# A change to a kernel

A Trainium2 kernel in raw Bass. Each change is traced through the code before it is run; then its result is given, and at the end why.

## The inputs

The reference program's inputs, by name, type and shape:

~~~text
x: float32 [256, 512]
src: int32 [4352]
dst: int32 [4352]
edge_weight: float32 [4352]
L0_gnn_W: float32 [512, 512]
L0_gnn_b: float32 [512]
L0_mix_W_qkv: float32 [512, 1536]
L0_mix_random_matrix: float32 [64, 32]
L0_mix_W_out: float32 [512, 512]
L0_mix_b_out: float32 [512]
L0_ffn_Wg: float32 [512, 8]
L0_ffn_bg: float32 [8]
L0_ffn_W1: float32 [8, 512, 64]
L0_ffn_b1: float32 [8, 64]
L0_ffn_W2: float32 [8, 64, 512]
L0_ffn_b2: float32 [8, 512]
L1_gnn_weight: float32 [512, 512]
L1_gnn_bias: float32 [512]
L1_mix_w_qkv: float32 [1536, 512]
L1_mix_b_qkv: float32 [1536]
L1_mix_w_proj: float32 [512, 512]
L1_mix_b_proj: float32 [512]
L1_mix_w_feat: float32 [256, 512]
L1_ffn_ln1_g: float32 [512]
L1_ffn_ln1_b: float32 [512]
L1_ffn_Wr: float32 [512, 64]
L1_ffn_codebook: float32 [64, 64]
L1_ffn_W1: float32 [64, 512, 64]
L1_ffn_b1: float32 [64, 64]
L1_ffn_W2: float32 [64, 64, 512]
L1_ffn_b2: float32 [64, 512]
L1_ffn_Ws1: float32 [512, 1024]
L1_ffn_bs1: float32 [1024]
L1_ffn_Ws2: float32 [1024, 512]
L1_ffn_bs2: float32 [512]
L1_ffn_ffln_g: float32 [512]
L1_ffn_ffln_b: float32 [512]
L1_ffn_Wf1: float32 [512, 64]
L1_ffn_bf1: float32 [64]
L1_ffn_Wf2: float32 [64, 512]
L1_ffn_bf2: float32 [512]
~~~

## The kernel

This version passes the check below. Parts that the changes do not touch are left out, as marked.

~~~python
from contextlib import ExitStack
import numpy as np
import concourse.bass as bass
from concourse import mybir
ALU = mybir.AluOpType
ACT = mybir.ActivationFunctionType
F32 = mybir.dt.float32
F32R = mybir.dt.float32r
F16 = mybir.dt.float16
I32 = mybir.dt.int32
U32 = mybir.dt.uint32
P = 128
T = 256
D = 512
NT = T // P
KT = D // P
EDGES = 4352
ET = EDGES // P
# ... lines 19 to 25 left out
SHARED_GROUPS = 2
GROUPS = SHARED_GROUPS + E1 * DFF // D
UNITS = P * DFF // D
LN_EPS = 1e-5
NORM_EPS = 1e-6
DENOM_EPS = 1e-8
TEMP = 0.7
SHARED_SCALE = 0.25
LO_SCALE = 4096.0
VW = D // 2 + 2
ZW = D // 2 + HEADS // 2
HOTS = 8
# ... lines 38 to 44 stand in the diff
V0, GNN0, OUT0, UP0, DOWN0, GNN1, K1, Q1, V1, PROJ1, FFN1 = range(11)
STATIC_AT = K1
def ffn1_blocks():
    order = [("up", 0)]
    for g in range(GROUPS):
        if g + 1 < GROUPS:
            order.append(("up", g + 1))
        order.append(("down", g))
    return order
FFN1_ORDER = ffn1_blocks()
BLOCKS = FFN1 + len(FFN1_ORDER)
STEADY = FFN1_ORDER.index(("up", SHARED_GROUPS))
# ... lines 57 to 61 left out
def raw_index(i):
    return UNSPLIT + i + (1 if i >= STATIC_AT else 0)
RAW_STATIC = UNSPLIT + STATIC_AT
N_RAW = UNSPLIT + BLOCKS + 1
COL_B1_0, COL_LN_G, COL_LN_B, COL_FF_G, COL_FF_B, COL_BK, COL_BQ, COL_B1 = 0, 4, 8, 12, 16, 20, 24, 28
COL_BF1 = COL_B1 + 4 * GROUPS
COLS = COL_BF1 + 1
SM_R, SM_WG = 0, HD
SMALL = HD + KT * E0
ST_FEAT, ST_RF = 0, KT * M1
STATIC = ST_RF + KT * P
ROW_GNN1, ROW_PROJ1 = 0, 1
# ... lines 74 to 80 stand in the diff
SERIES = {
    "bn": LN, "mv": LN, "var": LN, "rstd": LN, "xn": NORMS,
    "turned": NORMS, "hi": CUTS, "lo": CUTS,
    "f": (("q", 1), ("k", 1), ("kv", 2), ("k1", 4), ("q1", 4), ("v1", 2)),
    "done": (("fold", 4), ("q", 1), ("k", 1), ("v", 2), ("g_a", 1), ("kv", 1), ("g_b", 1), ("z", 2),
             ("agg0", 2), ("o", 2),
             ("lg0", 1), ("s", 2), ("k1", 2), ("q1", 2), ("v1", 2), ("ksum1", 1),
             ("kv1", 2), ("p1", 2), ("r", 1), ("lg1", 1)),
}
def series(name):
    stage, _, what = name.rpartition("_")
    before = 0
    for other, times in SERIES.get(what, ()):
        if other == stage:
            return f"all_{what}", before
        before += times
    return name, 0
def nth(name, n):
    return series(name)[1] + n
def last_use(i):
    if i < FFN1:
        return (("v_done", 2), ("g_b_done", 1), ("o_done", 2), ("ffn0_up", 2),
# ... lines 103 to 109 stand in the diff
        sems = {}
        def sem(name):
            name = series(name)[0]
            if name not in sems:
                sems[name] = ctx.enter_context(nc.semaphore(name))
            return sems[name]
        bank = [ctx.enter_context(nc.psum_tensor(f"bank{i}", [P, 512], F32)) for i in range(8)]
        raw = sb("raw", [P, RAWS, 2048])
        w_hi = [sb(f"w_hi{i}", [P, 2048], F32R) for i in range(SLOTS)]
        w_lo = [sb(f"w_lo{i}", [P, 2048], F32R) for i in range(SLOTS)]
        st_hi = sb("static_hi", [P, STATIC], F32R)
        st_lo = sb("static_lo", [P, STATIC], F32R)
# ... lines 122 to 126 left out
        v_hi = sb("v_hi", [P, NT * 2 * VW], F32R)
        v_lo = sb("v_lo", [P, NT * 2 * VW], F32R)
        pr_hi = sb("proj_hi", [P, 1024], F32R)
        pr_lo = sb("proj_lo", [P, 1024], F32R)
        wide_hi = sb("wide_hi", [P, 2048], F32R)
        wide_lo = sb("wide_lo", [P, 2048], F32R)
# ... lines 133 to 136 left out
        fa = sb("fa", [P, 1024])
        fb = sb("fb", [P, 1024])
        adj_hi = sb("adj_hi", [P, 2, 512], F32R)
        adj_lo = sb("adj_lo", [P, 2, 512], F32R)
        sel = sb("sel", [P, (GROUPS - SHARED_GROUPS) * P], F16)
        rows = sb("rows", [P, 3, D])
        colsb = sb("colsb", [P, COLS])
        smr = sb("small_raw", [P, SMALL])
        b2s = sb("b2s", [E1 + 1, D])
        wf2s = sb("wf2s", [P, D])
        cbs = sb("cbs", [64, E1])
        bgs = sb("bgs", [P, E0])
# ... lines 149 to 157 stand in the diff
        ones32 = sb("ones32", [P, 2])
        pcol = sb("pcol", [P, 4])
        mhalf = sb("mhalf", [P, 2])
        warm = sb("warm", [P, 2])
        st = sb("bnst", [P, NT, 6])
        mv = sb("mv", [P, NT, 2])
        ve = sb("ve", [P, NT])
        rstd = sb("rstd", [P, NT])
        ve2 = sb("ve2", [P, NT])
        rstd2 = sb("rstd2", [P, NT])
        nrm = sb("nrm", [P, 2, 8])
        rden = sb("rden", [P, 2, 8])
# ... lines 170 to 181 left out
        deg = sb("deg", [P, NT])
# ... lines 183 to 188 left out
        hots = (adj_hi[:, :, :].rearrange("p a b -> p (a b)"), adj_lo[:, :, :].rearrange("p a b -> p (a b)"),
                st_hi[:, 0:4 * T], st_lo[:, 0:4 * T], w_hi[spare][:, 0:4 * T], w_hi[spare][:, 4 * T:8 * T],
                w_lo[spare][:, 0:4 * T], w_lo[spare][:, 4 * T:8 * T])
        assert len(hots) == HOTS and spare == UP0
        def flat(t):
            return t[:, :, :].rearrange("p a b -> p (a b)")
        def f32(ap):
            return ap.bitcast(F32)
        def tile_of(t, tt):
            return t[:, 0:KT * T].rearrange("p (k t) -> p k t", k=KT)[:, :, tt * P:(tt + 1) * P]
        def tile_of_bank(b):
            return bank[b][:, :].rearrange("p (k t) -> p k t", k=KT)
        def values(t, tt, at=0, to=D // 2):
            return t[:, 2 * tt * VW:2 * (tt + 1) * VW].rearrange("p (m c) -> p m c", m=2)[:, :, at:to]
        def halves(b):
# ... lines 204 to 212 stand in the diff
                if r >= RAWS + UNSPLIT:
                    sp.wait_ge(sem("raw_used"), at(r - RAWS - UNSPLIT + 1, lap, BODY))
                elif r >= RAWS:
                    sp.wait_ge(sem("fold_done"), nth("fold_done", 2 * (r - RAWS) + 2))
                sp.dma_start(raw[:, r % RAWS, :], stream[at(r, lap, BODY)]).then_inc(sem(f"raw_in{r % RAWS}"), 16)
            sp.dma_start(smr[:, :], small).then_inc(sem("small_in"), 16)
            load(0)
            sp.dma_start(bgs[:, :], bg[0, :].partition_broadcast(P)).then_inc(sem("bg_in"), 16)
            load(1)
            sp.dma_start(colsb[:, :], cols).then_inc(sem("cols_in"), 16)
            sp.dma_start(rows[0:2, ROW_V1, :], rows0).then_inc(sem("rows0_in"), 16)
            load(2)
            sp.dma_start(b2s[0:E0, :], b2_0).then_inc(sem("b2_0_in"), 16)
            sp.dma_start(b2s[E1:E1 + 1, :], rows1[3:4, :]).then_inc(sem("shared_in"), 16)
            sp.dma_start(cbs[:, :], codebook).then_inc(sem("codebook_in"), 16)
            sp.dma_start(rows[:, 0:2, :], rows1[0:2, :].partition_broadcast(P)).then_inc(sem("rows1_in"), 16)
            steady = N_RAW - LAPS * BODY
            for r in range(3, steady):
                load(r)
                if r == 10:
                    sp.wait_ge(sem("o_done"), nth("o_done", 2))
                    sp.dma_start(rows[:, ROW_V1, :], rows1[ROW_V1, :].partition_broadcast(P))\
                      .then_inc(sem("v1_row_in"), 16)
                if r == 14:
                    sp.wait_ge(sem("ffn0_out"), 2)
                    sp.dma_start(b2s[0:E1, :], b2_1).then_inc(sem("b2_1_in"), 16)
                    sp.wait_ge(sem("wf2_zero"), 1)
                    sp.dma_start(wf2s[64:P, :], wf2).then_inc(sem("wf2_in"), 16)
                    sp.dma_start(wf2s[0:1, :], rows1[4:5, :]).then_inc(sem("wf2_in"), 16)
            with sp.Fori(0, LAPS) as lap:
                for k in range(BODY):
                    load(steady + k, lap)
            sp.wait_ge(sem("y_done"), 2)
            sp.dma_start(out[0:P, :], xs[:, 0, :]).then_inc(sem("stored"), 16)
            for h in range(2):
                a = slice(h * 256, (h + 1) * 256)
                sp.wait_ge(sem("y_done"), 3 + h)
                sp.dma_start(out[P:2 * P, a], xs[:, 1, a]).then_inc(sem("stored"), 16)
            sp.wait_ge(sem("stored"), 16 * 3)
        @block.gpsimd
        def _(pool):
# ... lines 254 to 271 left out
            rsqrt("ln0")
            def base1():
                pool.wait_ge(sem("rows1_in"), 16)
                for n, row in enumerate((ROW_GNN1, ROW_PROJ1)):
                    for tt in range(NT):
# ... lines 277 to 280 left out
                        pool.tensor_tensor(base[:, tt, :], (base if n else xs)[:, tt, :], rows[:, row, :],
# ... lines 282 to 300 left out
        def _(pe):
# ... lines 302 to 325 left out
            def keep_clock(n, b, operand):
                for _ in range(n):
                    pe.matmul(bank[b][:, :], operand[:, 0:P], operand[:, 0:512], start=True, stop=True)
# ... lines 329 to 344 left out
            def edges(j):
# ... lines 346 to 348 left out
                for h in range(2):
# ... lines 350 to 352 left out
                    ins = pe.matmul(bank[h][:, :], lhs, hot[:, T:3 * T], start=(j == 0), stop=(j == ET - 1))
# ... lines 354 to 356 left out
            def fold(n, m):
# ... lines 358 to 365 left out
            def query(m):
                pe.wait_ge(sem("ln0_lo"), nth("ln0_lo", 2))
                pe.wait_ge(sem("fold_lo"), nth("fold_lo", 2))
                for kt in range(KT):
                    a = slice(kt * 512 + m * P, kt * 512 + (m + 1) * P)
                    b = slice(kt * T, (kt + 1) * T)
                    ins = mm3(bank[2][:, m * T:(m + 1) * T], wide_hi[:, a], wide_lo[:, a], xT_hi[:, b], xT_lo[:, b],
# ... lines 373 to 375 left out
            def key(tt):
                pe.wait_ge(sem("fold_lo"), nth("fold_lo", 4))
                for kt in range(KT):
                    a = slice(kt * T + tt * P, kt * T + (tt + 1) * P)
                    b = slice(kt * 512 + T, kt * 512 + 2 * T)
                    ins = mm3(bank[3][:, tt * T:(tt + 1) * T], xT_hi[:, a], xT_lo[:, a], wide_hi[:, b],
                              wide_lo[:, b], kt == 0, kt == KT - 1)
                if tt == 1:
                    ins.then_inc(sem("k_done"), 1)
            def key_values(m):
                pe.wait_ge(sem("k_lo"), nth("k_lo", 1))
                pe.wait_ge(sem("v_lo"), nth("v_lo", 2))
                pe.wait_ge(sem("value_ones"), NT)
                for tt in range(NT):
                    a = slice(tt * T + m * P, tt * T + (m + 1) * P)
                    b = slice((2 * tt + m) * VW, (2 * tt + m + 1) * VW)
                    ins = mm3(bank[2 + m][:, 0:VW], kf_hi[:, a], kf_lo[:, a], v_hi[:, b], v_lo[:, b],
# ... lines 393 to 399 stand in the diff
                if TURN_AT <= j < TURN_AT + NT:
                    turn("ln0", j - TURN_AT)
                if FOLD_AT <= j < FOLD_AT + 2 * KT:
                    fold((j - FOLD_AT) // KT, (j - FOLD_AT) % KT)
                if j in (QUERY_AT, QUERY_AT + 1):
                    query(j - QUERY_AT)
                if j in (KEY_AT, KEY_AT + 1):
                    key(j - KEY_AT)
                if VALUE_AT <= j < VALUE_AT + NT * KT:
                    tokens_out("v_done", (4, 5), V0, (j - VALUE_AT) // KT, ((j - VALUE_AT) % KT,))
                if GNN_AT <= j < GNN_AT + KT:
# ... lines 411 to 413 left out
            tokens_out("g_b_done", (6, 7), GNN0, 1)
            def aggregate(tag, part, tt, hs=(0, 1)):
                for h in hs:
                    a = slice(part * T + tt * P, part * T + (tt + 1) * P)
                    b = slice(h * D, (h + 1) * D)
                    ins = mm3(bank[tt][:, :], adj_hi[:, h, a], adj_lo[:, h, a], pr_hi[:, b], pr_lo[:, b],
                              h == 0, h == 1)
                    if h == 1:
                        ins.then_inc(sem(tag), 1)
            pe.wait_ge(sem("kv_lo"), nth("kv_lo", 1))
            for tt in range(NT):
                for m in range(2):
                    a = slice(m * T + tt * P, m * T + (tt + 1) * P)
# ... lines 427 to 434 stand in the diff
                    pe.matmul(bank[7][:, 2 * tt:2 * tt + 2], adj_hi[:, h, a], ones[:, 0:2], start=(h == 0), stop=False)
# ... lines 436 to 449 stand in the diff
                    .then_inc(sem("o_done"), 1)
            def spread(tag, g, n, lap=None):
                if g:
                    pe.wait_ge(sem(f"{tag}_act_lo"), at(nth(f"{tag}_act_lo", 2 * g - 2), lap, BODY))
                units = sel[:, n * P:(n + 1) * P] if lap is None else sel[:, bass.ds(lap * (2 * P) + n * P, P)]
                pe.matmul(bank[6 + g % 2][:, 0:T], units, combT16[:, :], start=True, stop=True)\
                  .then_inc(sem(f"{tag}_spread"), 1)
            def up_part(tag, i, g, j, mm):
                for kt in range(KT):
                    a = slice(kt * D + (2 * j + mm) * P, kt * D + (2 * j + mm + 1) * P)
                    b = slice(kt * T, (kt + 1) * T)
# ... lines 461 to 475 left out
            def down_part(i, g, tt, m, first, last=False):
                a = slice((g % 2) * 1024 + m * T + tt * P, (g % 2) * 1024 + m * T + (tt + 1) * P)
                b = slice(m * D, (m + 1) * D)
                return mm3(bank[tt][:, :], wide_hi[:, a], wide_lo[:, a], w_hi[i % SLOTS][:, b],
# ... lines 480 to 511 left out
                    a = slice(kt * T + tt * P, kt * T + (tt + 1) * P)
                    b = slice(SM_WG + kt * E0, SM_WG + (kt + 1) * E0)
                    ins = pe.matmul(bank[4][:, 8 + tt * 8:16 + tt * 8], fb[:, a], smr[:, b], start=(kt == 0),
                                    stop=(kt == KT - 1))
                return ins
            pe.wait_ge(sem("cols_in"), 16)
            pe.wait_ge(sem(f"raw_in{RAW_STATIC % RAWS}"), nth(f"raw_in{RAW_STATIC % RAWS}", 16 * (RAW_STATIC // RAWS + 1)))
            keep_clock(9, 0, adj_hi[:, 0, :])
            turn("ln1", 0)
            for kt in range(KT):
                a = slice(ST_RF + kt * P, ST_RF + (kt + 1) * P)
                ins = pe.matmul(bank[4][:, 0:1], raw[:, RAW_STATIC % RAWS, a], colsb[:, COL_FF_B + kt:COL_FF_B + kt + 1],
# ... lines 524 to 530 stand in the diff
            pe.wait_ge(sem("x1"), 2)
            pe.wait_ge(sem("ln1_hi"), nth("ln1_hi", 2))
            first = [(w_hi[UP0 % SLOTS][:, kt * D:kt * D + P], w_lo[UP0 % SLOTS][:, kt * D:kt * D + P],
                      xT_hi[:, kt * T:(kt + 1) * T], xT_lo[:, kt * T:(kt + 1) * T]) for kt in range(KT)]
            early(bank[2][:, 0:T], first, "b")
            after_low(bank[2][:, 0:T], first, "b", "ln1_lo", 2)
            up_part("ffn0", UP0, 0, 0, 1)
            for tt in range(NT):
                pe.wait_ge(sem("comb0"), tt + 1)
                ins = pe.transpose(bank[5][:, tt * P:(tt + 1) * P], comb[:, tt, :], ident[:, :])
            ins.then_inc(sem("comb0_turned"), 1)
            up_part("ffn0", UP0, 0, 1, 0)
# ... lines 543 to 570 left out
            def features(n, name, b):
                pe.wait_ge(sem(f"{name}_lo"), nth(f"{name}_lo", 2))
                for tt in range(NT):
                    for kt in range(KT):
                        a = slice(n * 1024 + kt * T + tt * P, n * 1024 + kt * T + (tt + 1) * P)
                        f = slice(ST_FEAT + kt * M1, ST_FEAT + (kt + 1) * M1)
                        ins = mm3(bank[b][:, tt * M1:(tt + 1) * M1], wide_hi[:, a], wide_lo[:, a], st_hi[:, f],
# ... lines 578 to 598 left out
            for tt in range(NT):
                a = slice(tt * M1, (tt + 1) * M1)
                pe.matmul(bank[7][:, 0:M1], ones[:, :], kf_hi[:, a], start=(tt == 0), stop=False)
                ins = pe.matmul(bank[7][:, 0:M1], ones[:, :], kf_lo[:, a], start=False, stop=(tt == NT - 1))
            ins.then_inc(sem("ksum1_done"), 1)
            pe.wait_ge(sem("v1_lo"), nth("v1_lo", 2))
            for m in range(2):
# ... lines 606 to 612 left out
                for tt in range(NT):
                    a = slice(tt * M1 + m * P, tt * M1 + (m + 1) * P)
                    b = slice(tt * D, (tt + 1) * D)
                    ins = mm3(bank[(6, 2)[m]][:, :], kf_hi[:, a], kf_lo[:, a], v_hi[:, b], v_lo[:, b], tt == 0,
# ... lines 617 to 632 left out
            for tt in range(NT):
                grouped(bank[2 + tt][:, :], token_parts(v_hi, v_lo, PROJ1, tt), "a", "y1_lo", 2).then_inc(sem("p1_done"), 1)
# ... lines 635 to 639 left out
            for tt in range(NT):
                turn("ln4", tt, True)
                keep_clock((10, 8)[tt], 0, st_hi[:, :])
# ... lines 643 to 672 left out
                          stop=True).then_inc(sem("f2_done"), 1)
            halves_of = ((0, D // 2), (D // 2, D))
            pe.wait_ge(sem("base3"), 1)
            keep_clock(4, 0, st_hi[:, :])
            router_and_f("f1_done", 2, 0, P, "ln5", 1)
            turn("ln5", 1)
            pe.wait_ge(sem("wf2_in"), 32)
            pe.wait_ge(sem("f2_ones"), 1)
            f2(4, 0, *halves_of[0])
            router_and_f("f1_done", 2, P, 2 * P, "ln5", 2)
            f2(3, 0, *halves_of[1])
            f2(5, 1, *halves_of[0])
# ... lines 685 to 692 stand in the diff
                r = raw_index(i)
                act.wait_ge(sem(f"raw_in{r % RAWS}"), at(nth(f"raw_in{r % RAWS}", 16 * (r // RAWS + 1)), lap, 16))
                if i >= SLOTS:
                    event, n = last_use(i - SLOTS)
                    act.wait_ge(sem(event), at(nth(event, n), lap, BODY))
                act.activation(w_hi[i % SLOTS][:, :], raw[:, r % RAWS, :], ACT.Copy).then_inc(sem("hi_cut"), 1)
            def high_static():
                r = RAW_STATIC
                act.wait_ge(sem("static_scaled"), 1)
                act.activation(st_hi[:, :], raw[:, r % RAWS, 0:STATIC], ACT.Copy).then_inc(sem("static_hi_cut"), 1)
            def high(tag, o, i, wait, n, scale=1.0):
                act.wait_ge(sem(wait), nth(wait, n))
                act.activation(o, i, ACT.Copy, scale=scale).then_inc(sem(f"{tag}_hi"), 1)
            def high_turned(tag, o, tt):
                high(tag, tile_of(o, tt), tile_of_bank(6 + tt), f"{tag}_turned", tt + 1)
            def affine_high(tag, g, b, tt):
# ... lines 709 to 714 left out
                high(tag, tile_of(xT_hi, tt), tile_of(fb, tt), f"{tag}_affine", 2 * tt + 2)
            def high_fold(n, h):
                high("fold", folded(wide_hi, n, h), bank[2 + 2 * n + h][:, :].rearrange("p (m c) -> p m c", m=2),
# ... lines 718 to 721 left out
            act.wait_ge(sem("ew_cut"), 2)
            for j in range(ET):
                act.wait_ge(sem("hot_src"), j + 1)
                hot = hots[j % HOTS]
                ins = act.activation(hot[:, 2 * T:3 * T], f32(hot[:, T:2 * T]), ACT.Copy, scale=f32(ew_hi[:, j:j + 1]))
                if j in ACT_LO:
                    ins = act.activation(hot[:, 3 * T:4 * T], f32(hot[:, T:2 * T]), ACT.Copy, scale=ew_lo[:, j:j + 1])
                ins.then_inc(sem("hot_w"), 1)
                if j in (8, 9):
                    high_turned("ln0", xT_hi, j - 8)
                if j in (10, 11, 13, 15):
                    n = (10, 11, 13, 15).index(j)
                    high_fold(n // 2, n % 2)
                if j in (12, 19, 30):
                    high_block((12, 19, 30).index(j))
                if j == 20:
                    elu_exp("q", fa[:, 0:512], fa[:, 512:1024])
                if j == 21:
                    high("q", qf_hi[:, :], fb[:, 0:512], "q_f", 1)
                if j == 22:
                    elu_exp("k", fb[:, 512:1024], xn[:, 0, :])
                if j == 23:
                    high("k", kf_hi[:, :], xn[:, 1, :], "k_f", 1)
# ... lines 745 to 760 stand in the diff
                act.wait_ge(sem("ln1_turned"), nth("ln1_turned", tt + 1))
                act.activation(tile_of(fb, tt), tile_of_bank(6 + tt), ACT.Copy).then_inc(sem("ln1_full"), 1)
                high_turned("ln1", xT_hi, tt)
            for tt in range(NT):
                act.wait_ge(sem("negmax0"), tt + 1)
                act.activation(pe_[:, tt, 0:E0], lg[:, tt, 0:E0], ACT.Exp, bias=wk[:, tt, 0:1],
                               accum_out=wk[:, tt, 1:2]).then_inc(sem("sum0"), 1)
            def hidden(tag, func, g, col, lap=None):
                for j in range(2):
                    act.wait_ge(sem(f"{tag}_up"), at(nth(f"{tag}_up", 2 * g + j + 1), lap, BODY))
                    if g:
                        act.wait_ge(sem(f"{tag}_act_lo"), at(nth(f"{tag}_act_lo", 2 * g - 1 + j), lap, BODY))
# ... lines 773 to 782 left out
            for tt in range(NT):
                high_turned("ln2", xT_hi, tt)
            high_block(8)
            for tt in range(NT):
                high("sup", pr_hi[:, tt * D:(tt + 1) * D], bank[tt][:, :], "s_done", tt + 1)
            for name, n, f, sq in (("k1", 0, fa, flat(xn)), ("q1", 1, fb, fa)):
                for h in range(2):
                    a = slice(h * 512, (h + 1) * 512)
                    high(name, wide_hi[:, n * 1024 + h * 512:n * 1024 + (h + 1) * 512], f[:, a], f"{name}_f",
# ... lines 792 to 804 left out
            high("kp", kf_hi[:, :], fb[:, 512:1024], "kp", 2, M1 ** -0.5)
            high_block(11)
            for tt in range(NT):
                high("v1", v_hi[:, tt * D:(tt + 1) * D], xn[:, tt, :], "v1_f", tt + 1)
# ... lines 809 to 814 left out
            high("qp", qf_hi[:, :], bank[3][:, :], "qp_turned", 1, M1 ** -0.5)
            for m in range(2):
                high("kv1", xT_hi[:, m * D:(m + 1) * D], bank[(6, 2)[m]][:, :], "kv1_done", m + 1)
            for h in range(2):
                high("y1", v_hi[:, h * 512:(h + 1) * 512], bank[4 + h][:, :], "y1_turned", h + 1)
# ... lines 820 to 845 left out
            for tt in range(NT):
                a = slice(tt * P, (tt + 1) * P)
                high_turned("ln5", xT_hi, tt)
# ... lines 849 to 853 left out
        def _(dve):
# ... lines 855 to 865 left out
            def normalize(tag, tile, tt, out):
                dve.wait_ge(sem(f"{tag}_rstd"), nth(f"{tag}_rstd", tt + 1))
                dve.tensor_scalar(out, tile, mv[:, tt, 0:1], rstd[:, tt:tt + 1], ALU.subtract,
                                  ALU.mult).then_inc(sem(f"{tag}_xn"), 1)
            def low(tag, o, i, hi, n=1):
                dve.wait_ge(sem(f"{tag}_hi"), nth(f"{tag}_hi", n))
                dve.tensor_tensor(o, i, f32(hi), ALU.subtract).then_inc(sem(f"{tag}_lo"), 1)
            def low_turned(tag, lo, hi, tt):
                low(tag, tile_of(lo, tt), tile_of_bank(6 + tt), tile_of(hi, tt), tt + 1)
            def low_block(i, lap=None):
                dve.wait_ge(sem("hi_cut"), at(i + 1, lap, BODY))
                dve.tensor_tensor(w_lo[i % SLOTS][:, :], raw[:, raw_index(i) % RAWS, :],
                                  f32(w_hi[i % SLOTS][:, :]), ALU.subtract).then_inc(sem("raw_used"), 1)
            def low_static():
                dve.wait_ge(sem("static_hi_cut"), 1)
                dve.tensor_tensor(st_lo[:, :], raw[:, RAW_STATIC % RAWS, 0:STATIC], f32(st_hi[:, :]),
                                  ALU.subtract).then_inc(sem("raw_used"), 1)
            x_tiles = [xs[:, tt, :] for tt in range(NT)]
            xn_tiles = [xn[:, tt, :] for tt in range(NT)]
            fa_tiles = [fa[:, tt * D:(tt + 1) * D] for tt in range(NT)]
            dve.memset(ones32[:, :], 1.0).then_inc(sem("ones32_made"), 1)
            dve.wait_ge(sem("ones32_made"), 1)
            dve.tensor_copy(ones[:, :], ones32[:, 0:1].to_broadcast([P, P])).then_inc(sem("ones_made"), 1)
            for tt in range(NT):
                dve.tensor_copy(values(v_hi, tt, D // 2, VW), ones32[:, 0:1].unsqueeze(2).to_broadcast([P, 2, 2]))
                dve.tensor_scalar(values(v_lo, tt, D // 2, VW), ones32[:, 0:1].unsqueeze(2).to_broadcast([P, 2, 2]),
                                  0.0, None, ALU.mult).then_inc(sem("value_ones"), 1)
            for q in range(4):
# ... lines 894 to 902 stand in the diff
                if j >= HOTS:
                    dve.wait_ge(sem("hot_used"), j - HOTS + 1)
                dve.tensor_scalar(hots[j % HOTS][:, T:2 * T], iota[:, :], edge_f[:, 0, j:j + 1], None,
                                  ALU.is_equal).then_inc(sem("hot_src"), 1)
            def hot_target(j):
                return dve.tensor_scalar(hots[j % HOTS][:, 0:T], iota[:, :], edge_f[:, 1, j:j + 1], None, ALU.is_equal)
            def hot_rest(j):
                return dve.tensor_scalar(hots[j % HOTS][:, 3 * T:4 * T], iota[:, :], edge_f[:, 0, j:j + 1],
                                         ew_lo[:, j:j + 1], ALU.is_equal, ALU.mult)
            hot_source(0)
# ... lines 913 to 921 stand in the diff
                    folded(wide_hi, n, h), 2 * n + h + 1)
            for j in range(ET):
                if j > 1:
                    hot_source(j)
                ins = hot_target(j) if j else None
                if j not in ACT_LO:
                    ins = hot_rest(j)
                ins.then_inc(sem("hot"), 1)
                if j in (3, 4):
                    stats("ln0", x_tiles[j - 3], j - 3, f"x{j - 3}_in", 16)
                if j in (5, 6):
                    normalize("ln0", x_tiles[j - 5], j - 5, xn_tiles[j - 5])
                if j in (10, 11):
# ... lines 935 to 946 stand in the diff
                    dve.tensor_scalar(pcol[64:P, 2:3], pcol[64:P, 0:1], -64.0, None, ALU.add).then_inc(sem("pmod"), 1)
                    dve.wait_ge(sem("pmod"), 1)
                    dve.tensor_scalar(sel[:, :], sel[:, :], pcol[:, 2:3], pcol[:, 3:4], ALU.is_equal,
                                      ALU.mult).then_inc(sem("sel_made"), 1)
                if j in (14, 22, 31):
                    low_block((14, 22, 31).index(j))
                if j == 20:
                    dve.wait_ge(sem("q_done"), nth("q_done", 1))
                    dve.tensor_scalar(fa[:, 0:512], bank[2][:, :], 0.0, None, ALU.min).then_inc(sem("q_min"), 1)
                if j == 21:
                    dve.wait_ge(sem("q_exp"), 1)
                    dve.scalar_tensor_tensor(out=fb[:, 0:512], in0=bank[2][:, :], scalar=0.0, in1=fa[:, 512:1024],
                                             op0=ALU.max, op1=ALU.add).then_inc(sem("q_f"), 1)
                if j == 22:
                    dve.wait_ge(sem("k_done"), nth("k_done", 1))
                    dve.tensor_scalar(fb[:, 512:1024], bank[3][:, :], 0.0, None, ALU.min).then_inc(sem("k_min"), 1)
                    low("q", qf_lo[:, :], fb[:, 0:512], qf_hi[:, :])
                if j == 23:
                    dve.wait_ge(sem("k_exp"), 1)
                    dve.scalar_tensor_tensor(out=xn[:, 1, :], in0=bank[3][:, :], scalar=0.0, in1=xn[:, 0, :],
                                             op0=ALU.max, op1=ALU.add).then_inc(sem("k_f"), 1)
                if j == 24:
                    low("k", kf_lo[:, :], xn[:, 1, :], kf_hi[:, :])
# ... lines 970 to 975 stand in the diff
            dve.wait_ge(sem("blockmask"), 1)
            dve.wait_ge(sem("q_lo"), nth("q_lo", 1))
            for m in range(2):
                dve.tensor_tensor(fb[:, m * ZW:m * ZW + 256], bank[2 + m][:, 0:256], blockmask[:, :],
                                  ALU.mult).then_inc(sem("kv_f"), 1)
                dve.tensor_tensor(fb[:, m * ZW + 256:(m + 1) * ZW], blockmask[:, 0:256:HD],
                                  bank[2 + m][:, 256:257].to_broadcast([P, 4]), ALU.mult).then_inc(sem("ksums"), 1)
            for h in range(2):
# ... lines 984 to 990 stand in the diff
                    dve.tensor_scalar(nrm[:, tt, 4 * m:4 * m + 4], z_banks[tt][m][:, 256:ZW], NORM_EPS, None,
                                      ALU.add).then_inc(sem("nrm"), 1)
                dve.wait_ge(sem("nrm"), 2 * tt + 2)
                dve.reciprocal(rden[:, tt, :], nrm[:, tt, :]).then_inc(sem("rden"), 1)
                if tt == 1:
                    dve.wait_ge(sem("deg_done"), 1)
                    dve.tensor_copy(deg[:, :], bank[7][:, 0:4:2]).then_inc(sem("deg"), 1)
                dve.wait_ge(sem("rden"), tt + 1)
                for m in range(2):
                    ins = dve.tensor_tensor(xn[:, tt, m * 256:(m + 1) * 256].rearrange("p (h f) -> p h f", h=4),
                                            z_banks[tt][m][:, 0:256].rearrange("p (h f) -> p h f", h=4),
                                            rden[:, tt, 4 * m:4 * m + 4].unsqueeze(2).to_broadcast([P, 4, HD]), ALU.mult)
                ins.then_inc(sem("z_xn"), 1)
            dve.wait_ge(sem("deg"), 1)
            dve.reciprocal(degr[:, :], deg[:, :]).then_inc(sem("degr"), 1)
            for tt in range(NT):
                low_turned("z", v_lo, v_hi, tt)
            dve.wait_ge(sem("degr"), 1)
            for tt in range(NT):
# ... lines 1010 to 1015 stand in the diff
                dve.wait_ge(sem("mixed0"), tt + 1)
                dve.tensor_tensor(xs[:, tt, :], bank[2 + tt][:, :], base[:, tt, :], ALU.add).then_inc(sem("x1"), 1)
                stats("ln1", x_tiles[tt], tt, "x1", tt + 1)
                normalize("ln1", x_tiles[tt], tt, xn_tiles[tt])
            for tt in range(NT):
                dve.wait_ge(sem("ln1_full"), tt + 1)
                low("ln1", tile_of(xT_lo, tt), tile_of(fb, tt), tile_of(xT_hi, tt), tt + 1)
            def select(n, tt, k):
                w = (E0, E1)[n]
                dve.max(top[:, tt, :], lg[:, tt, 0:w]).then_inc(sem(f"top{n}"), 1)
                dve.wait_ge(sem(f"top{n}"), nth(f"top{n}", tt + 1))
# ... lines 1027 to 1030 left out
            def spread_halves(n, b):
# ... lines 1032 to 1036 left out
                dve.scalar_tensor_tensor(out=combT16[64:P, :], in0=b[64:P, 0:T], scalar=LO_SCALE,
                                         in1=combT16[64:P, :], op0=ALU.mult, op1=ALU.subtract)\
# ... lines 1039 to 1058 left out
            def hidden(tag, g, routed, lap=None):
                for j in range(2):
# ... lines 1061 to 1073 left out
                    else:
                        dve.tensor_scalar(wide_hi[:, o], fa[:, a], SHARED_SCALE, None, ALU.mult)\
                           .then_inc(sem(f"{tag}_act_hi"), 1)
                        dve.wait_ge(sem(f"{tag}_act_hi"), nth(f"{tag}_act_hi", 2 * g + j + 1))
                        dve.scalar_tensor_tensor(out=wide_lo[:, o], in0=fa[:, a], scalar=SHARED_SCALE,
                                                 in1=f32(wide_hi[:, o]), op0=ALU.mult, op1=ALU.subtract)\
# ... lines 1080 to 1083 left out
                    dve.tensor_copy(wide_hi[:, o], fb[:, a]).then_inc(sem(f"{tag}_act_hi"), 1)
                    dve.wait_ge(sem(f"{tag}_act_hi"), at(nth(f"{tag}_act_hi", 2 * g + j + 1), lap, BODY))
                    dve.tensor_tensor(wide_lo[:, o], fb[:, a], f32(wide_hi[:, o]), ALU.subtract)\
# ... lines 1087 to 1095 left out
            low_block(5)
# ... lines 1097 to 1105 left out
            low_block(6)
            low_block(7)
            for tt in range(NT):
                low("sup", pr_lo[:, tt * D:(tt + 1) * D], bank[tt][:, :], pr_hi[:, tt * D:(tt + 1) * D], tt + 1)
# ... lines 1110 to 1114 left out
            for name, n, f, sq, col in (("k1", 0, fa, flat(xn), COL_BK), ("q1", 1, fb, fa, COL_BQ)):
# ... lines 1116 to 1121 left out
                for h in range(2):
                    a = slice(h * 512, (h + 1) * 512)
                    o = slice(n * 1024 + h * 512, n * 1024 + (h + 1) * 512)
                    low(name, wide_lo[:, o], f[:, a], wide_hi[:, o], h + 1)
# ... lines 1126 to 1131 left out
                else:
                    low_block(8)
            def low_scaled(tag, lo, i, hi):
                dve.wait_ge(sem(f"{tag}_hi"), nth(f"{tag}_hi", 1))
                dve.scalar_tensor_tensor(out=lo, in0=i, scalar=M1 ** -0.5, in1=f32(hi), op0=ALU.mult,
                                         op1=ALU.subtract).then_inc(sem(f"{tag}_lo"), 1)
            low_scaled("kp", kf_lo[:, :], fb[:, 512:1024], kf_hi[:, :])
            dve.wait_ge(sem("v1_row_in"), 16)
            for tt in range(NT):
                dve.wait_ge(sem("v1_done"), nth("v1_done", tt + 1))
                dve.tensor_tensor(xn[:, tt, :], bank[4 + tt][:, :], rows[:, ROW_V1, :], ALU.add)\
                   .then_inc(sem("v1_f"), 1)
            for tt in range(NT):
                a = slice(tt * D, (tt + 1) * D)
                low("v1", v_lo[:, a], xn[:, tt, :], v_hi[:, a], tt + 1)
            negative_norms(1, "q1")
            low_block(9)
            low_block(10)
            low_scaled("qp", qf_lo[:, :], bank[3][:, :], qf_hi[:, :])
            for m in range(2):
                a = slice(m * D, (m + 1) * D)
                low("kv1", xT_lo[:, a], bank[(6, 2)[m]][:, :], xT_hi[:, a], m + 1)
            dve.wait_ge(sem("ksum1_done"), nth("ksum1_done", 1))
            for tt in range(NT):
                q = fb[:, tt * M1:(tt + 1) * M1]
                dve.tensor_tensor_reduce(q, q, bank[7][:, 0:M1], M1 ** -0.5, DENOM_EPS, ALU.mult, ALU.add,
                                         deg[:, tt:tt + 1]).then_inc(sem("den1"), 1)
            dve.wait_ge(sem("den1"), 2)
            dve.reciprocal(degr[:, :], deg[:, :]).then_inc(sem("denr1"), 1)
            for h in range(2):
                a = slice(h * 512, (h + 1) * 512)
                low("y1", v_lo[:, a], bank[4 + h][:, :], v_hi[:, a], h + 1)
# ... lines 1164 to 1174 left out
            for tt in range(NT):
# ... lines 1176 to 1183 left out
                dve.tensor_scalar(xn[:, tt, :], xs[:, tt, :], mv[:, tt, 0:1], rstd2[:, tt:tt + 1], ALU.subtract,
                                  ALU.mult).then_inc(sem("ln4_xn"), 1)
            affine("ln4", COL_LN_G, COL_LN_B, 1)
            for tt in range(NT):
                low("ln4", tile_of(xT_lo, tt), tile_of(fb, tt), tile_of(xT_hi, tt), tt + 1)
# ... lines 1189 to 1193 left out
            low_block(11)
# ... lines 1195 to 1213 left out
            def ffn1_step(n, lap=None, cut=True):
# ... lines 1215 to 1217 left out
                if cut:
                    low_block(FFN1 + n + SLOTS, lap)
            hidden("ffn1", 0, False)
            low_block(12)
            hidden("ffn1", 1, False)
            spread_halves(1, bank[4])
            low_block(13)
            for n in range(STEADY):
                low_block(FFN1 + n + SLOTS)
# ... lines 1227 to 1249 left out
def blocks_of(m):
    return m.reshape(KT, P, -1).transpose(1, 0, 2).reshape(P, -1)
def interleaved(m):
    e, h, c = m.shape
    return m.reshape(e, h // UNITS, UNITS, c).transpose(1, 0, 2, 3).reshape(e * h, c)
def kernel(**inputs):
    import concourse.bacc as bacc
    from concourse.bass_utils import run_bass_kernel_spmd
    w = {k: np.asarray(v) for k, v in inputs.items()}
# ... lines 1259 to 1271 left out
    static = np.zeros((P, 2048), np.float32)
    static[:, ST_FEAT:ST_RF] = blocks_of(w["L1_mix_w_feat"].T)
    static[:, ST_RF:ST_RF + KT * P] = blocks_of(np.concatenate([w["L1_ffn_Wr"], w["L1_ffn_Wf1"]], 1))
    packed = [blocks_of(b) for b in blocks]
    packed.insert(RAW_STATIC, static)
    cols = np.zeros((P, COLS), np.float32)
    b1_0 = interleaved(w["L0_ffn_b1"][:, :, None])
    b1 = np.concatenate([interleaved(b[:, :, None]) for b in w["L1_ffn_b1"].reshape(-1, D // DFF, DFF)])
    for at, v in ((COL_B1_0, b1_0), (COL_LN_G, w["L1_ffn_ln1_g"]), (COL_LN_B, w["L1_ffn_ln1_b"]),
                  (COL_FF_G, w["L1_ffn_ffln_g"]), (COL_FF_B, w["L1_ffn_ffln_b"]), (COL_BK, w["L1_mix_b_qkv"][0:D]),
                  (COL_BQ, w["L1_mix_b_qkv"][D:2 * D]), (COL_B1, w["L1_ffn_bs1"]), (COL_B1 + 8, b1)):
        v = v.reshape(-1, P).T
        cols[:, at:at + v.shape[1]] = v
    cols[64:P, COL_BF1] = w["L1_ffn_bf1"]
    small = np.zeros((P, SMALL), np.float32)
# ... lines 1287 to 1294 stand in the diff
                           w["L1_ffn_bf2"]]),
        "codebook": w["L1_ffn_codebook"].T, "b2_0": w["L0_ffn_b2"], "b2_1": w["L1_ffn_b2"],
        "wf2": w["L1_ffn_Wf2"],
    }
    arrays = {k: np.ascontiguousarray(v) for k, v in arrays.items()}
    nc = bacc.Bacc("TRN2", target_bir_lowering=False, num_devices=1)
    aps = {k: nc.dram_tensor(k, v.shape, mybir.dt.from_np(v.dtype), kind="ExternalInput").ap()
           for k, v in arrays.items()}
    out = nc.dram_tensor("out", (T, D), F32, kind="ExternalOutput").ap()
    gnn_kernel(nc, out=out, **aps)
    r = run_bass_kernel_spmd(nc, [arrays], core_ids=[0])
    return r.results[0]["out"]
~~~

## The check

Each version is built for the chip and then run in the instruction-level simulator with its race detector on. The run must end, and the outputs must be finite and agree with the reference within bounds. A version can fail by a data race, a semaphore race, a deadlock, NaN or inf, wrong values, a read of memory that it has not written, or a refusal by the build. The simulator fills memory that was never written with NaN and refuses most reads of bytes that still belong to an earlier tile.

## Change 1, to the kernel above

~~~diff
--- before.py
+++ after.py
@@ -38,7 +38,7 @@
 FOLD_AT, TURN_AT, QUERY_AT, KEY_AT, VALUE_AT = 4, 5, 12, 14, 16
 GNN_AT = VALUE_AT + NT * KT
 KV_AT = (30, 32)
-ACT_LO = ()
+ACT_LO = tuple(range(1, 20, 2))
 SLOTS = 4
 RAWS = 4
 UNSPLIT = 2
@@ -74,7 +74,7 @@
 ROW_V1 = 2
 NORMS = (("ln0", 2), ("z", 2), ("ln1", 2), ("ln2", 2), ("ln4", 2), ("ln5", 2))
 LN = (("ln0", 2), ("ln1", 2), ("ln2", 2), ("ln3", 2), ("ln5", 2))
-CUTS = (("ln0", 2), ("fold", 4), ("q", 1), ("k", 1), ("v", 2), ("pr_a", 1), ("adj", 2), ("kv", 1), ("pr_b", 1),
+CUTS = (("ln0", 2), ("fold", 4), ("q", 1), ("k", 1), ("v", 2), ("rows", 1), ("pr_a", 1), ("adj", 2), ("kv", 1), ("pr_b", 1),
         ("z", 2), ("ln1", 2),
         ("ln2", 2), ("sup", 2), ("k1", 2), ("q1", 2), ("kp", 1), ("v1", 2), ("qp", 1), ("kv1", 2), ("y1", 2),
         ("ln4", 2), ("ln5", 2))
@@ -103,7 +103,7 @@
                 ("ffn0_out", 2), ("s_done", 2), ("k1_done", 2), ("q1_done", 2), ("v1_done", 2), ("p1_done", 2))[i]
     kind, g = FFN1_ORDER[i - FFN1]
     return f"ffn1_{kind}", 2 * g + 2
-def gnn_kernel(nc, x, src, dst, ew, stream, cols, small, bg, rows0, rows1, codebook, b2_0, b2_1, wf2, out):
+def gnn_kernel(nc, x, edges, stream, cols, small, bg, rows0, rows1, codebook, b2_0, b2_1, wf2, out):
     with ExitStack() as ctx:
         def sb(name, shape, dt=F32):
             return ctx.enter_context(nc.sbuf_tensor(name, shape, dt))
@@ -149,9 +149,8 @@
         ident = sb("ident", [P, P])
         iota = sb("iota", [P, T])
         blockmask = sb("blockmask", [P, 256])
-        edge_i = sb("edge_i", [P, 2, ET], I32)
+        edge_i = sb("edge_i", [P, 3, ET], I32)
         edge_f = sb("edge_f", [P, 2, ET])
-        ewf = sb("ewf", [P, ET])
         ew_hi = sb("ew_hi", [P, ET], F32R)
         ew_lo = sb("ew_lo", [P, ET])
         ones = sb("ones", [P, P], F32R)
@@ -204,9 +203,10 @@
             return b[:, :].rearrange("p (m c) -> p m c", m=2)
         def folded(t, n, h):
             return t[:, :].rearrange("p (m c) -> p m c", m=KT)[:, 2 * h:2 * h + 2, n * T:(n + 1) * T]
+        ewf = edge_i[:, 2, :].bitcast(F32)
         @block.sync
         def _(sp):
-            sp.dma_start(edge_i[:, 0, :], src).then_inc(sem("src_in"), 16)
+            sp.dma_start(edge_i[:, 2, :], edges[:, 2, :]).then_inc(sem("ew_in"), 16)
             for tt in range(NT):
                 sp.dma_start(xs[:, tt, :], x[tt * P:(tt + 1) * P, :]).then_inc(sem(f"x{tt}_in"), 16)
             def load(r, lap=None):
@@ -393,7 +393,7 @@
                               tt == 0, tt == NT - 1)
                 if m == 1:
                     ins.then_inc(sem("kv_done"), 1)
-            for _ in range(12):
+            for _ in range(8):
                 pe.matmul(bank[0][:, 0:P], ident[:, :], ident[:, :], start=True, stop=True)
             for j in range(ET):
                 edges(j)
@@ -427,8 +427,8 @@
                     b = slice(m * ZW, (m + 1) * ZW)
                     ins = mm3(z_banks[tt][m][:, 0:ZW], qf_hi[:, a], qf_lo[:, a], wide_hi[:, b], wide_lo[:, b], True, True)
                 ins.then_inc(sem("z_done"), 1)
-            pe.wait_ge(sem("pr_b_lo"), nth("pr_b_lo", 1))
             pe.wait_ge(sem("ones_made"), 1)
+            pe.wait_ge(sem("adj_lo"), nth("adj_lo", 2))
             for tt in range(NT):
                 for h in range(2):
                     a = slice(tt * P, (tt + 1) * P)
@@ -436,14 +436,16 @@
                     ins = pe.matmul(bank[7][:, 2 * tt:2 * tt + 2], adj_lo[:, h, a], ones[:, 0:2], start=False,
                                     stop=(h == 1))
             ins.then_inc(sem("deg_done"), 1)
+            pe.wait_ge(sem("pr_b_lo"), nth("pr_b_lo", 1))
             aggregate("agg0_done", 0, 0)
             for tt in range(NT):
                 turn("z", tt)
             aggregate("agg0_done", 0, 1)
             weights_ready(pe, OUT0)
-            pe.wait_ge(sem("rows0_in"), 16)
-            for tt in range(NT):
-                pe.matmul(bank[2 + tt][:, :], f32(ones[0:2, :]), rows[0:2, ROW_V1, :], start=True, stop=False)
+            pe.wait_ge(sem("rows_lo"), nth("rows_lo", 1))
+            for tt in range(NT):
+                pe.matmul(bank[2 + tt][:, :], ones[0:2, :], wide_hi[0:2, 1024:1024 + D], start=True, stop=False)
+                pe.matmul(bank[2 + tt][:, :], ones[0:2, :], wide_lo[0:2, 1024:1024 + D], start=False, stop=False)
             for tt in range(NT):
                 pe.wait_ge(sem("z_hi"), nth("z_hi", tt + 1))
                 grouped(bank[2 + tt][:, :], token_parts(v_hi, v_lo, OUT0, tt), "a", "z_lo", tt + 1, False)\
@@ -524,7 +526,6 @@
                                 start=(kt == 0), stop=(kt == KT - 1))
             ins.then_inc(sem("shift_done"), 1)
             turn("ln1", 1)
-            keep_clock(3, 0, adj_hi[:, 0, :])
             logits0(0)
             logits0(1).then_inc(sem("lg0_done"), 1)
             weights_ready(pe, UP0)
@@ -685,8 +686,7 @@
             f2(0, 1, *halves_of[1])
         @block.scalar
         def _(act):
-            act.dma_start(edge_i[:, 1, :], dst).then_inc(sem("dst_in"), 16)
-            act.dma_start(ewf[:, :], ew).then_inc(sem("ew_in"), 16)
+            act.dma_start(edge_i[:, 0:2, :], edges[:, 0:2, :]).then_inc(sem("ends_in"), 16)
             act.wait_ge(sem("mhalf_made"), 1)
             act.activation(warm[:, :], mhalf[:, :], ACT.Exp)
             def high_block(i, lap=None):
@@ -745,16 +745,18 @@
                 if j in (25, 29):
                     tt = (j - 25) // 4
                     high("v", values(v_hi, tt), halves(bank[4 + tt]), "v_done", tt + 1)
+                if j == 30:
+                    high("rows", wide_hi[0:2, 1024:1024 + D], rows[0:2, ROW_V1, :], "rows0_in", 16)
                 if j == 31:
                     high("pr_a", pr_hi[:, 0:D], bank[6][:, :], "g_a_done", 1)
             for h in range(2):
                 high("adj", adj_hi[:, h, :], bank[h][:, :], "hot_used", ET)
             high("kv", wide_hi[:, 0:2 * ZW], fb[:, 0:2 * ZW], "ksums", 2)
+            high("pr_b", pr_hi[:, D:2 * D], bank[7][:, :], "g_b_done", 1)
             high_block(3)
-            high("pr_b", pr_hi[:, D:2 * D], bank[7][:, :], "g_b_done", 1)
+            for tt in range(NT):
+                high_turned("z", v_hi, tt)
             high_block(4)
-            for tt in range(NT):
-                high_turned("z", v_hi, tt)
             high_block(5)
             high_block(6)
             for tt in range(NT):
@@ -894,9 +896,8 @@
                 dve.memset(pcol[32 * q:32 * q + 32, 1:2], float(q))
             dve.memset(pcol[0:64, 3:4], 1.0)
             dve.memset(pcol[64:P, 3:4], 1.0 / LO_SCALE).then_inc(sem("pcol_made"), 1)
-            dve.wait_ge(sem("src_in"), 16)
-            dve.wait_ge(sem("dst_in"), 16)
-            dve.tensor_copy(edge_f[:, :, :], edge_i[:, :, :]).then_inc(sem("edges"), 1)
+            dve.wait_ge(sem("ends_in"), 16)
+            dve.tensor_copy(edge_f[:, :, :], edge_i[:, 0:2, :]).then_inc(sem("edges"), 1)
             dve.wait_ge(sem("edges"), 1)
             dve.wait_ge(sem("iota_made"), 1)
             def hot_source(j):
@@ -913,9 +914,9 @@
             hot_target(0)
             hot_source(1)
             dve.wait_ge(sem("ew_in"), 16)
-            dve.tensor_copy(ew_hi[:, :], ewf[:, :]).then_inc(sem("ew_cut"), 1)
+            dve.tensor_copy(ew_hi[:, :], ewf).then_inc(sem("ew_cut"), 1)
             dve.wait_ge(sem("ew_cut"), 1)
-            dve.tensor_tensor(ew_lo[:, :], ewf[:, :], f32(ew_hi[:, :]), ALU.subtract).then_inc(sem("ew_cut"), 1)
+            dve.tensor_tensor(ew_lo[:, :], ewf, f32(ew_hi[:, :]), ALU.subtract).then_inc(sem("ew_cut"), 1)
             dve.wait_ge(sem("ew_cut"), 2)
             def low_fold(n, h):
                 low("fold", folded(wide_lo, n, h), bank[2 + 2 * n + h][:, :].rearrange("p (m c) -> p m c", m=2),
@@ -935,12 +936,12 @@
                     low_turned("ln0", xT_lo, xT_hi, j - 10)
                 if j in (11, 13, 15, 17):
                     low_fold((j - 11) // 4, (j - 11) // 2 % 2)
-                if j == 12:
+                if j == 27:
                     dve.wait_ge(sem("heads_made"), 1)
                     dve.wait_ge(sem("pcol_made"), 1)
                     dve.tensor_scalar(blockmask[:, :], blockmask[:, :], pcol[:, 1:2], None,
                                       ALU.is_equal).then_inc(sem("blockmask"), 1)
-                if j == 13:
+                if j == 28:
                     dve.wait_ge(sem("pidx_made"), 1)
                     dve.tensor_copy(pcol[0:64, 2:3], pcol[0:64, 0:1])
                     dve.wait_ge(sem("experts_made"), 1)
@@ -970,6 +971,8 @@
                 if j in (26, 30):
                     tt = (j - 26) // 4
                     low("v", values(v_lo, tt), halves(bank[4 + tt]), values(v_hi, tt), tt + 1)
+                if j == 31:
+                    low("rows", wide_lo[0:2, 1024:1024 + D], rows[0:2, ROW_V1, :], wide_hi[0:2, 1024:1024 + D])
                 if j == 32:
                     low("pr_a", pr_lo[:, 0:D], bank[6][:, :], pr_hi[:, 0:D])
             dve.wait_ge(sem("kv_done"), nth("kv_done", 1))
@@ -984,7 +987,6 @@
                 low("adj", adj_lo[:, h, :], bank[h][:, :], adj_hi[:, h, :], h + 1)
             low("kv", wide_lo[:, 0:2 * ZW], fb[:, 0:2 * ZW], wide_hi[:, 0:2 * ZW])
             low("pr_b", pr_lo[:, D:2 * D], bank[7][:, :], pr_hi[:, D:2 * D])
-            low_block(3)
             for tt in range(NT):
                 dve.wait_ge(sem("z_done"), nth("z_done", tt + 1))
                 for m in range(2):
@@ -1010,6 +1012,7 @@
                 dve.wait_ge(sem("agg0_done"), nth("agg0_done", tt + 1))
                 dve.scalar_tensor_tensor(out=base[:, tt, :], in0=bank[tt][:, :], scalar=degr[:, tt:tt + 1],
                                          in1=xs[:, tt, :], op0=ALU.mult, op1=ALU.add).then_inc(sem("mixed0"), 1)
+            low_block(3)
             low_block(4)
             for tt in range(NT):
                 dve.wait_ge(sem("o_done"), nth("o_done", tt + 1))
@@ -1287,8 +1290,8 @@
     small[0:HD, 0:FD] = small[HD:P, FD:HD] = w["L0_mix_random_matrix"]
     small[:, SM_WG:] = blocks_of(w["L0_ffn_Wg"])
     arrays = {
-        "x": w["x"], "src": w["src"].reshape(P, ET), "dst": w["dst"].reshape(P, ET),
-        "ew": w["edge_weight"].reshape(P, ET), "stream": np.stack(packed), "cols": cols, "small": small,
+        "x": w["x"], "edges": np.stack([w["src"].reshape(P, ET), w["dst"].reshape(P, ET),
+                                        w["edge_weight"].reshape(P, ET).view(np.int32)], 1), "stream": np.stack(packed), "cols": cols, "small": small,
         "bg": w["L0_ffn_bg"].reshape(1, E0),
         "rows0": np.stack([w["L0_gnn_b"], w["L0_mix_b_out"]]),
         "rows1": np.stack([w["L1_gnn_bias"], w["L1_mix_b_proj"], w["L1_mix_b_qkv"][2 * D:], w["L1_ffn_bs2"],
~~~

### Trace

1. Hunks in order.
- `ACT_LO`: empty becomes the odd numbers 1..19. The fourth quarter of those `hots` slots moves from the vector engine to the scalar engine.
- `CUTS`: `("rows", 1)` goes in between `v` and `pr_a`, shifting `all_hi` and `all_lo` numbering.
- Signature and tables: one `edges` input; `edge_i` is [P,3,ET]; `ewf` is a float view of plane 2.
- Sync queue: plane 2 arrives under `ew_in`. Scalar queue: planes 0 and 1 arrive under `ends_in`.
- Warm-up matmuls on bank 0: 12 becomes 8.
- PE: the `pr_b_lo` wait moves below the degree matmuls (bank 7), which now wait for `adj_lo`.
- PE: the bias into banks 2 and 3 is taken from `wide_hi`/`wide_lo[0:2, 1024:1536]` after `rows_lo`.
- PE: `keep_clock(3, ...)` is removed.
- Scalar: `rows` cut at j=30; `pr_b` cut ahead of `high_block(3)`; `z` cuts ahead of `high_block(4)`.
- Vector: `ends_in` wait, `ewf` operand, mask work moved to j=27 and 28, `rows` low cut at j=31, `low_block(3)` moved after the `mixed0` loop.
- Host: packed `edges` array.

2. `ACT_LO`. At j=0 `ins` is None, but 0 is not in the tuple, so `hot_rest(0)` supplies it. At j=1 `ins = hot_target(1)` takes the `hot` increment. Scalar then writes `hot[:, 3T:4T]` from `hot[:, T:2T]` scaled by `ew_lo[:, 1:2]`, and this last instruction carries `hot_w`. Is the slot free at j=9? `hot_source(9)` waits `hot_used` ≥ 2, and scalar waits `hot_src` ≥ 10, so the earlier use of slot 1 is finished. `ew_lo` is covered by `act.wait_ge(sem("ew_cut"), 2)`. At j=20 the vector path is used again. The PE waits inside `edges` are left out; `hot_w` already had to guard the third quarter. This closes.

3. Edge inputs. `edge_f` copies `edge_i[:, 0:2, :]` after `ends_in` 16, and both planes come in that one DMA. `ew_hi` reads plane 2 after `ew_in` 16. Plane 2 holds the float bits through `.view(np.int32)` and is read back through `.bitcast(F32)`, so values are kept. No other reader of `src_in` or `dst_in` is printed. This closes.

4. Cumulative numbering. Scalar order is v (j=25, 29), rows (30), pr_a (31), adj twice, kv, pr_b, z twice. The list order is v, rows, pr_a, adj, kv, pr_b, z. Vector order of low cuts is v (26, 30), rows (31), pr_a (32), adj, adj, kv, pr_b, z. With ln0 2, fold 4, q 1, k 1, v 2, the counts are: v ends at 10, rows 11, pr_a 12, adj 14, kv 15, pr_b 16, z 18. Issue and numbering agree.

5. Does the `rows` cut overwrite fold weights in `wide_hi` still being read? Columns 1024:1536 belong to kt=2 of `query` and `key`. Scalar has waited `k_f` at j=23, and the vector engine produced `k_f` after `k_done`, which follows both halves of `key`; `q_done` came earlier. The low cut at j=31 comes after the vector engine's own `k_done` wait at j=22. The kv cut uses columns 0:520 only. Both operands of the new bias matmul are F32R on partitions 0:2, written before `rows_lo` 11. The later load into `rows[:, ROW_V1, :]` waits `o_done` 2, which follows that wait. This closes.

6. Degree matmuls. Who else uses bank 7 here? `tokens_out("g_b_done", (6, 7), GNN0, 1)` fills it for token tile 1, and it is read by scalar in `high("pr_b", pr_hi[:, D:2 * D], bank[7][:, :], "g_b_done", 1)` and by vector in `low("pr_b", pr_lo[:, D:2 * D], bank[7][:, :], ...)`. The degree matmuls write `bank[7][:, 2 * tt:2 * tt + 2]`, so tt=0 covers columns 0:2 and tt=1 columns 2:4, with `start=(h == 0)`.
Before the change PE waited `pr_b_lo` (all_lo ≥ 16) first. That implied the vector read had finished, and the scalar one too, since the low cut waits `pr_b_hi`. Now the waits before the write are `kv_lo` (≥ 15), `ones_made` and `adj_lo` (≥ 14).

7. Does another path order the write after the reads? PE reaches the degree matmuls through the z matmuls, whose only wait printed is `kv_lo`, value 15. The vector engine raises all_lo to 15 with the kv low cut and then issues the pr_b low cut, which raises it to 16. At 15 that read of bank 7 need not have begun. On scalar, the pr_b high cut comes after the kv high cut; the kv low cut proves only the kv high cut, not its successor. PE's own program order places the g_b matmuls first but says nothing of their readers. The `pr_b_lo` wait now stands after `ins.then_inc(sem("deg_done"), 1)`, too late. Nothing printed orders the two.
The reads cover all 512 columns, so columns 0:4 truly overlap; even apart from overlap, the Trainium skill's PSUM page says a TensorE write and a ScalarE or VectorE read in the same bank and quadrant at once raise a collision. A read that came late would also pick up degree sums in columns 0:4 of the projected features.
This is a data race on bank 7.

8. Could the z matmuls' length make it harmless? Two tiles of two products delay PE, and the two reads may finish meanwhile. That is timing only; no semaphore carries it, and the race detector judges ordering.

9. Remaining places. Moving `low_block(3)`: it waits `hi_cut` 4, and scalar issues `high_block(3)` right after pr_b. `high_block(4)` needs raw 6, whose load waits `raw_used` 1; `high_block(5)` needs raw 7 and `raw_used` 2. `high_block(6)` needs raw 9 and `raw_used` 4, which is `low_block(3)`; that needs `agg0_done`, whose PE inputs (pr_b, adj, z turns) precede it. No cycle is seen. `high_block(3)` overwrites the spare hot slot only after `hot_used` ET.
The z turns write banks 6 and 7 after the `z_xn` increments. The vector engine issues its `deg` copy before the second tile's `z_xn`. The first turn uses bank 6, so the deg copy of bank 7 is not touched by it.
The masks at j=27 and 28 keep their waits; `blockmask` is read after the loop behind `blockmask` 1. The removed warm-ups increment nothing in the printed lines.

10. Weighing. The build shows no illegal operand, the waits can all be met, and numbering agrees. The fault is the degree write into bank 7 with pr_b readers unordered against it, independent of schedule as an ordering gap. The forecast is a reported data race on bank 7, ahead of any wrong value in columns 0:4.

Verdict before the run: it fails with a data race (chance of passing: 4 in 100).

### Result

The version failed with a data race.

~~~text
PsumBankConflict: PSUM bank conflict (core 0): PE WRITE(bank7) and the earlier Activation READ(bank7) both use PSUM bank 7, partitions 0-31, and nothing orders them: the earlier instruction is Activation instruction #67 and engine PE is only synchronized with Activation instructions through #66.
Prior Instruction I-1742 : ACT Activation wait:S[all_done]>=11 out=[dt.float32r@proj_hi_set+512:[[1024, 128], [1, 512]]] in=[dt.float32@bank7_set:[[512, 128], [1, 512]], 0, 1, 0] func=ActivationFunctionType.Copy  update:S[all_hi]++1
Current Instruction I-633 :  PE Matmult wait:S[all_lo]>=14 out=[dt.float32@bank7_set:[[512, 128], [1, 2]]] in=[dt.float32r@ones_set:[[128, 128], [1, 2]], dt.float32r@adj_hi_set:[[1024, 128], [1, 128]]] start_tensor_calc=True stop_tensor_calc=False tile_size=(128, 128) tile_position=(0, 0) 
~~~

## Trying a fix

Step 7 found it: I-633 writes bank 7 behind `all_lo` 14 while Activation #67, I-1742, is the `pr_b` read; PE is synchronized through #66. The degree matmuls need `pr_b_lo`, 16, first. It covers both readers and, by vector order, `adj_lo`.

~~~diff
--- before.py
+++ after.py
@@ -429,5 +429,5 @@
                 ins.then_inc(sem("z_done"), 1)
             pe.wait_ge(sem("ones_made"), 1)
-            pe.wait_ge(sem("adj_lo"), nth("adj_lo", 2))
+            pe.wait_ge(sem("pr_b_lo"), nth("pr_b_lo", 1))
             for tt in range(NT):
                 for h in range(2):
@@ -437,5 +437,4 @@
                                     stop=(h == 1))
             ins.then_inc(sem("deg_done"), 1)
-            pe.wait_ge(sem("pr_b_lo"), nth("pr_b_lo", 1))
             aggregate("agg0_done", 0, 0)
             for tt in range(NT):
~~~

At `all_lo` 16 the vector read of bank 7 is complete, and that read waited for `pr_b_hi`, so the scalar read is complete too. Both `pr_b` cuts are issued before the vector engine waits for `z_done` or `deg_done`, so the earlier wait closes no cycle. The first `aggregate` still follows it. The remaining risk is a second fault, in the moved `low_block(3)`, the `rows` cut or the left-out waits of `edges`, that the race report hid. Chance of passing: 88 in 100.

The patched version passed the check.

The pass confirms that `pr_b_lo` before the degree matmuls orders bank 7 and closes no cycle; the patched version was not run on a chip. The patch cures the fault. It gives up the early start of the degree matmuls beside the `pr_b` cuts and keeps the other hunks, none of which was tested alone. Another bank whose readers have finished might keep that start, but `z_banks` is left out.

## Why change 1 failed

The deciding rule, in the Trainium skill's PSUM page, is that two engines may not use one bank and quadrant at once. The passing kernel's `pr_b_lo` wait, 15 there, protected both reads before the change. The page reports a hardware error and wrong data for such a collision, so a run on a chip is exposed to both whenever the accesses overlap.

The trace in hindsight. Steps 6 and 7 decided it, and the vector read of the same bank, which the message does not name, was likewise unordered. One number in step 6 is false: it gives all_lo ≥ 16 for the `pr_b_lo` wait before the change, which was 15, since `rows` was not yet in the list; the argument does not depend on it. The recount holds: rows 11, pr_a 12, adj 14, kv 15, pr_b 16, z 18, and `raw_used` 1, 2 and 4 for raw 6, 7 and 9. Step 2 rested on left-out PE waits inside `edges`. The patched version keeps the other edits and the degree copy from bank 7, so its pass found no fault in the edits that steps 2 to 5 and 9 closed. No second fault was named.

To carry over. When a semaphore wait moves below matmuls that write a PSUM bank, list every read and write of that bank and quadrant by another engine that may still be running, and check that a remaining wait covers each one, including the cut issued just after the one waited for.
